# A change to a kernel

A Trainium2 kernel in raw Bass for eight cores. Each change is traced through the code before it is run; then its result is given, and at the end why.

## The inputs

From the reference program:

~~~python
kernel_name = 'mk_conv_preact_d2_conv_nhwc256_80073b'
_drawn_inputs = setup_inputs
def setup_inputs(seed: int = 0):
    np.random.seed(seed)
    _w = jnp.asarray
    def _rec_inputs():
        import jax
        import jax.numpy as jnp
        _gk = jax.random.key(seed)
        x = -0.000125 + 0.9999 * jax.random.normal(jax.random.fold_in(_gk, 1), (8, 128, 128, 256), jnp.float32)
        return x
    x = _rec_inputs()
    def _L0_conv_setup():
        import jax, jax.numpy as jnp
        import numpy as np
        B, H, W, C = (8, 128, 128, 256)
        key = jax.random.key(seed)
        k1, k2 = jax.random.split(key)
        x = jax.random.normal(k1, (B, H, W, C), dtype=jnp.float32)
        gamma = jax.random.normal(k2, (), dtype=jnp.float32)
        return {'x': x, 'gamma': gamma}
    _L0_conv_all = _L0_conv_setup()
    _L0_conv_in = {k: v for k, v in _L0_conv_all.items() if k in ('gamma', )}
    del _L0_conv_all
    def _L1_conv_setup():
        import jax, jax.numpy as jnp
        import numpy as np
        B, H, W, C = (32, 64, 64, 256)
        CROP = 48
        ITER_N = 5
        def _conv2d_same(y, w, b):
            out = jax.lax.conv_general_dilated(y, w, window_strides=(1, 1), padding='SAME', dimension_numbers=('NHWC', 'HWIO', 'NHWC'))
            return out + b
        key = jax.random.key(seed)
        k0, k1, k2 = jax.random.split(key, 3)
        x = jax.random.normal(k0, (B, H, W, C), dtype=jnp.float32)
        w1 = jax.random.normal(k1, (3, 3, C, C), dtype=jnp.float32) * 0.02
        b1 = jnp.zeros((C,), dtype=jnp.float32)
        w2 = jax.random.normal(k2, (3, 3, C, C), dtype=jnp.float32) * 0.02
        b2 = jnp.zeros((C,), dtype=jnp.float32)
        return {'x': x, 'w1': w1, 'b1': b1, 'w2': w2, 'b2': b2}
    _L1_conv_all = _L1_conv_setup()
    _L1_conv_in = {k: v for k, v in _L1_conv_all.items() if k in ('w1', 'b1', 'w2', 'b2', )}
    del _L1_conv_all
    return {
        "x": x,
        "L0_conv_gamma": _L0_conv_in["gamma"],
        "L1_conv_w1": _L1_conv_in["w1"],
        "L1_conv_b1": _L1_conv_in["b1"],
        "L1_conv_w2": _L1_conv_in["w2"],
        "L1_conv_b2": _L1_conv_in["b2"],
    }
def setup_inputs(seed=0):
    import zlib
    import numpy as np
    out = dict(_drawn_inputs(seed))
    spreads = {'L1_conv_b1': (0.0, 0.8), 'L1_conv_b2': (0.0, 0.3)}
    factors = {'L1_conv_w1': 200.0, 'L1_conv_w2': 8.0}
    for name, (base, spread) in spreads.items():
        noise = np.random.default_rng([zlib.crc32(name.encode()), seed]).standard_normal(out[name].shape)
        drawn = base * np.exp(spread * noise) if base else spread * noise
        out[name] = jnp.asarray(drawn.astype(out[name].dtype))
    for name, factor in factors.items():
        out[name] = (out[name] * factor).astype(out[name].dtype)
    return out
~~~

## The kernel

This version passes the check below. Parts that the changes do not touch are left out, as marked.

~~~python
import concourse.bass as bass
from concourse import mybir
from contextlib import ExitStack
f32 = mybir.dt.float32
f16 = mybir.dt.float16
ALU = mybir.AluOpType
ACT = mybir.ActivationFunctionType
AX = mybir.AxisListType
CORES = 8
H, W_, C = 128, 128, 256
N = H * W_
P = 128
KB = C // P
GN = C // 32
NG = C // GN
EPS = 1e-5
CROP = 48
CR0 = (H - CROP) // 2
M = CROP * CROP
NJ = M // C
MAXNEG = -3.0e38
NT = W_
CT = 8
AG = 4
GROUPS = NT // AG
HL = 4
H_AHEAD, L_AHEAD = 3, 2
CROP_CHUNKS = list(range(CR0 // CT, (CR0 + CROP) // CT))
OTHER_CHUNKS = [c for c in range(NT // CT) if c not in CROP_CHUNKS]
CHUNK_ORDER = [0, 5, 1, 6, 2, 7, 3, 8, 4, 9, 11, 10, 12, 13, 14, 15]
GROUP_ORDER = [c * (CT // AG) + i for c in CHUNK_ORDER for i in range(CT // AG)]
LOADS = [(g * AG, AG) for g in GROUP_ORDER[:4]] + [(c * CT, CT) for c in CHUNK_ORDER[2:]]
LOAD_OF = [0, 1, 2, 3] + [2 + g // 2 for g in range(4, GROUPS)]
CROP_GROUPS = [g for g in range(GROUPS) if GROUP_ORDER[g] * AG // CT in CROP_CHUNKS]
RING_PAIRS = [GROUP_ORDER[g] * (AG // 2) + i for g in range(GROUPS - HL, GROUPS) for i in range(AG // 2)]
OTHER_PAIRS = [c * (CT // 2) + i for c in OTHER_CHUNKS for i in range(CT // 2) if c * (CT // 2) + i not in RING_PAIRS]
CROP_PAIRS = [c * (CT // 2) + i for c in CROP_CHUNKS for i in range(CT // 2)]
DVE_SUMS = tuple(g for g in range(GROUPS) if (g * 9) // 16 != (g * 9 + 9) // 16 and g < 28)
PE_SUMS = tuple(g for g in range(GROUPS) if g not in DVE_SUMS)
FOLD_AFTER = 28
QUADRANT = 32
UNIT_ROWS = 9
UNITS = [(r, min(UNIT_ROWS, CROP - r)) for r in range(0, CROP, UNIT_ROWS)]
CROPMM = [(u, m) for u in range(len(UNITS)) for m in range(KB)]
CB = 3
TP_BANKS = ("TP0", "TP1")
GRAM_BANKS, CROP_BANKS, COV_BANKS = TP_BANKS + ("G0", "G1"), TP_BANKS + ("MAT",), TP_BANKS + ("ROW",)
MAX_BANKS = GRAM_BANKS + ("COL",)
ROOT_BANKS = TP_BANKS + ("ROW", "MAT")
CHAIN = [("asm", "RRRRRR", GRAM_BANKS), ("rank", "RRTT", MAX_BANKS), ("max", "TT", MAX_BANKS), ("sw", "E", TP_BANKS),
         ("crop", "EEE", CROP_BANKS), ("cov", "EE", TP_BANKS), ("casm", "EE", COV_BANKS), ("norm", "TTT", ROOT_BANKS)]
CHAIN += [(f"n{i}", "TTT", ROOT_BANKS) for i in range(6)] + [(f"v{i}", "TTE" if i < 3 else "TE", ROOT_BANKS) for i in range(4)]
CHAIN += [("w1", "EE", ROOT_BANKS), ("w2", "EE", ROOT_BANKS), ("gate", "EE", ROOT_BANKS), ("last", "EE", ROOT_BANKS)]
def steps_of(chain):
    n, plan, kinds = 0, {}, {"R": 0, "T": 0, "E": 0}
    for stage, kinds_here, _ in chain:
        plan[stage] = []
        for kind in kinds_here:
            plan[stage].append((n, kind, kinds[kind]))
            n, kinds[kind] = n + 1, kinds[kind] + 1
    assert kinds["R"] == len(RING_PAIRS) and kinds["T"] == len(OTHER_PAIRS), kinds
    return plan, kinds["E"]
STEPS, EARLY = steps_of(CHAIN)
ALL_STEPS = [step for stage, *_ in CHAIN for step in STEPS[stage]]
def banks_of(chain):
    used, bank_of, before = {}, [], []
    for stage, _, banks in chain:
        for n, _, _ in STEPS[stage]:
            bank = min(banks, key=lambda b: used.get(b, -1))
            bank_of.append(bank)
            before.append(used.get(bank))
            used[bank] = n
    return bank_of, before
BANK_OF, BANK_BEFORE = banks_of(CHAIN)
LAST_R, LAST_T = (max(i for stage in ("asm", "rank", "max") for _, k, i in STEPS[stage] if k == kind) for kind in "RT")
EARLY_PAIRS = (RING_PAIRS + OTHER_PAIRS)[:EARLY]
LATE_PAIRS = CROP_PAIRS + (RING_PAIRS + OTHER_PAIRS)[EARLY:]
WARM_UP = 24
OBANKS = 6
DVE_EARLY = 4
POOL_EARLY = EARLY - DVE_EARLY
LATE_STORES = [2] * ((len(LATE_PAIRS) - 2) // 2) + [1, 1]
def filling(**steps):
    def fill(stage):
        for n, kind, i in STEPS[stage]:
            if kind in steps:
                steps[kind](n, i)
    return fill
def build(nc, x, gamma, w1, b1, w2, b2, out):
    x_rows = x.rearrange("b h w c -> (b h) w c")
    out_rows = out.rearrange("b h w c -> (b h) w c")
    tap1, tap2 = [w[1, 1, :, :].rearrange("(k p) n -> p k n", p=P) for w in (w1, w2)]
    ctx = ExitStack()
    with ctx:
        def sb(name, shape, dt=f32):
            return ctx.enter_context(nc.sbuf_tensor(name, shape, dt))
        def sem(name):
            return ctx.enter_context(nc.semaphore(name))
        xs = sb("xs", [P, NT, C])
        parts = sb("parts", [P, KB * NJ * 2 * C], f16)
        hl = parts[:, 0:HL * AG * 2 * C].rearrange("p (s t c) -> p s t c", s=HL, t=AG)
        ghl = parts[:, :].rearrange("p (k j a c) -> p k j a c", k=KB, j=NJ, a=2)
        accp, accd = sb("accp", [P, AG * C]), sb("accd", [P, AG * C])
        e0, e1 = sb("e0", [P, 2 * C]), sb("e1", [P, 3 * P])
        dgm = sb("dgm", [P, KB, 2, P])
        ident, onesf = sb("ident", [P, P]), sb("onesf", [P, P])
        ident16 = sb("ident16", [P, P], f16)
        ident2 = sb("ident2", [P, 2, P])
        ones16, share = sb("ones16", [P, QUADRANT], f16), sb("share", [P, P])
        i15 = sb("i15", [P, KB, C])
        mask = sb("mask", [P, KB, NG])
        nhalf, half = sb("nhalf", [P, KB]), sb("half", [P, 1])
        vecol = sb("vecol", [P, KB])
        w1c, w2c = sb("w1c", [P, KB, C]), sb("w2c", [P, KB, C])
        b1c, b2c = sb("b1c", [P, KB]), sb("b2c", [P, KB])
        gam = sb("gam", [P, 1])
        gst, gst1 = sb("gst", [P, 2, NG]), sb("gst1", [P, 2, NG])
        sqm, ve = sb("sqm", [P, NG]), sb("ve", [P, NG])
        dgr = sb("dgr", [P, KB, P])
        nm_row, s_row, ns_row = sb("nm_row", [P, C]), sb("s_row", [P, C]), sb("ns_row", [P, C])
        bz_row, beta, unused = sb("bz_row", [P, C]), sb("beta", [P, C]), sb("unused", [P, C])
        alpha = sb("alpha", [P, C])
        c0 = sb("c0", [P, NG])
        picks = sb("picks", [P, 2, KB, NG])
        mcol, nmcol, shcol, r0col = (sb(n, [P, KB]) for n in ("mcol", "nmcol", "shcol", "r0col"))
# ... lines 126 to 131 left out
        scores_v, V_v, Q_v = (sb(n, [P, KB, C + 1]) for n in ("scores", "V", "Q"))
        scores, V, Q = (m[:, :, 0:C] for m in (scores_v, V_v, Q_v))
        Sc, dgW = (sb(n, [P, KB, C]) for n in ("Sc", "dgW"))
        g32 = sb("g32", [P, CB, UNIT_ROWS * CROP])
        gsum = sb("gsum", [P, KB, C])
        td, trs, tr, itr, trm, sq, ss = (sb(n, [P, 2]) for n in (
            "td", "trs", "tr", "itr", "trm", "sq", "ss"))
        A_v = accp[:, 0:KB * (C + 1)].rearrange("p (k c) -> p k c", k=KB)
# ... lines 140 to 144 left out
        def bank(name):
            return ctx.enter_context(nc.psum_tensor(name, [P, 2 * C], f32))
        G0, G1, ROW, MAT, COL, X0 = (bank(n) for n in ("G0", "G1", "ROW", "MAT", "COL", "X0"))
        TP = [bank(f"TP{i}") for i in range(2)]
# ... lines 149 to 153 left out
        C_H, C_Z, C_TR, C_V = 0, 2, 4, 8
        x_in = [sem(f"x_in{i}") for i in range(len(LOADS))]
        weights_in, small_in = sem("weights_in"), sem("small_in")
        pool_const, dve_const = sem("pool_const"), sem("dve_const")
        h_done, l_done, gram_read = sem("h_done"), sem("l_done"), sem("gram_read")
        accd_done = sem("accd_done")
        t_done, hT_done, lT_done = sem("t_done"), sem("hT_done"), sem("lT_done")
        r_done, r_copied = sem("r_done"), sem("r_copied")
# ... lines 162 to 165 left out
        column_moved = sem("column_moved")
        o_done, late_done = sem("o_done"), sem("late_done")
        stored_late, stored_early = sem("stored_late"), sem("stored_early")
        t16_done, t16_copied = sem("t16_done"), sem("t16_copied")
        early_ps, early_done = sem("early_ps"), sem("early_done")
        scaled_pool, shifted_pool = sem("scaled_pool"), sem("shifted_pool")
        scaled_dve, shifted_dve = sem("scaled_dve"), sem("shifted_dve")
# ... lines 173 to 177 left out
        def groups(row):
            return row.rearrange("p (g d) -> p g d", d=GN)
        def spread(cols):
            return cols.rearrange("p (g a) -> p g a", a=1).broadcast_to([P, NG, GN])
        def diag_blocks(k):
            blocks = (e0, e1)[k][:, :].rearrange("p (b c) -> p b c", c=P)
            return blocks[:, 1:3, :] if k else blocks[:, 0:3:2, :]
        def both_rows(row):
            return row[:, :].rearrange("p (a c) -> p a c", a=1).broadcast_to([P, 2, C])
        def split_x(q):
            both = xs[:, 2 * q:2 * q + 2, :].bitcast(f16)
            return both[:, :, 0:C], both[:, :, C:2 * C]
        def ns_bank(i, product, m, columns):
            return ns_ring[(2 * (2 * i + product) + m) % 3][:, 0:columns]
        def part(k, a):
            return xs[:, :, :].bitcast(f16)[:, :, (2 * a + k) * P:(2 * a + k + 1) * P]
        def parts_read(g):
            before = sum(c <= g for c in CROP_GROUPS)
            return (t16_done, before * (AG // 2)) if g in CROP_GROUPS else (gram_read, g + 1 - before)
        def group_x(g):
            t0 = GROUP_ORDER[g] * AG
            return xs[:, t0:t0 + AG, :]
        @block.sync
        def _(sp):
            for i, (t0, n) in enumerate(LOADS):
                sp.dma_start(xs[:, t0:t0 + n, :], x_rows[:, t0:t0 + n, :]).then_inc(x_in[i], 16)
                if i == 7:
                    sp.dma_start(w1c[:, :, :], tap1).then_inc(weights_in, 16)
                    sp.dma_start(w2c[:, :, :], tap2).then_inc(weights_in, 16)
                    sp.dma_start(b1c[:, :], b1.rearrange("(k p) -> p k", p=P),
                                 allow_slow_non_contiguous=True).then_inc(small_in, 16)
                    sp.dma_start(b2c[:, :], b2.rearrange("(k p) -> p k", p=P),
                                 allow_slow_non_contiguous=True).then_inc(small_in, 16)
                    sp.dma_start(gam[:, :], gamma.rearrange("(a n) -> a n", a=1).broadcast_to([P, 1])).then_inc(small_in, 16)
            done = 0
            for n in LATE_STORES:
                done += n
                sp.wait_ge(late_done, done)
                t0 = 2 * LATE_PAIRS[done - n]
                sp.dma_start(out_rows[:, t0:t0 + 2 * n, :], xs[:, t0:t0 + 2 * n, :]).then_inc(stored_late, 16)
            sp.wait_ge(stored_late, 16 * len(LATE_STORES))
            sp.wait_ge(stored_early, 16 * (EARLY // 2))
        @block.gpsimd
        def _(pool):
            g = nc.gpsimd
            g.memset(ident[:, :], 0.0)
            g.memset(ones16[:, :], 1.0)
            g.memset(share[:, :], 1.0 / QUADRANT)
            g.memset(onesf[:, :], 1.0)
            g.memset(mask[:, :, :], 1.0)
            g.memset(nhalf[:, :], -0.5)
            g.memset(half[:, :], 0.5).then_inc(pool_const, 1)
            pool.wait_ge(pool_const, 1)
            g.affine_select(out=ident[:, :], in_=ident[:, :], compare_op=ALU.not_equal, fill=1.0, base=0,
                            pattern=[[-1, P]], channel_multiplier=1).then_inc(pool_const, 1)
            g.affine_select(out=mask[:, :, :], in_=mask[:, :, :], compare_op=ALU.is_ge, fill=0.0, base=0,
                            pattern=[[P, KB], [-GN, NG]], channel_multiplier=1).then_inc(pool_const, 1)
            pool.wait_ge(pool_const, 3)
            g.affine_select(out=mask[:, :, :], in_=mask[:, :, :], compare_op=ALU.is_ge, fill=0.0, base=GN - 1,
                            pattern=[[-P, KB], [GN, NG]], channel_multiplier=-1).then_inc(pool_const, 1)
            pool.wait_ge(e["ve"], 1)
            g.tensor_tensor(r0col[:, :], vecol[:, :], nhalf[:, :], ALU.pow).then_inc(e["r0"], 1)
            pool.wait_ge(e["wsph"], 1)
            g.tensor_tensor(wsp[:, :, 1, :], Wm[:, :, :], wsp[:, :, 0, :], ALU.subtract).then_inc(e["wsp"], 1)
            pool.wait_ge(e["ve1"], 1)
            g.tensor_tensor(r1col[:, :], vecol[:, :], nhalf[:, :], ALU.pow).then_inc(e["r1"], 1)
            pool.wait_ge(e["trm"], 1)
            g.tensor_tensor(sq[:, 0:1], trm[:, 0:1], half[:, :], ALU.pow).then_inc(e["sq"], 1)
            for i, P_next in enumerate((scores_v, V_v)):
                pool.wait_ge(mat_act, 3 * i + 1)
                pool.wait_ge(mat_dve, 3 * i + 1)
                g.tensor_copy(P_next[:, :, C:C + 1], Q_v[:, :, C:C + 1]).then_inc(column_moved, 1)
            pool.wait_ge(e["beta"], 1)
            for i, q in enumerate(EARLY_PAIRS[:POOL_EARLY]):
                pool.wait_ge(early_done, i + 1)
                dst = xs[:, 2 * q:2 * q + 2, :]
                g.tensor_tensor(dst, dst, both_rows(alpha), ALU.mult).then_inc(scaled_pool, 1)
                pool.wait_ge(scaled_pool, i + 1)
                g.tensor_tensor(dst, dst, both_rows(beta), ALU.add).then_inc(shifted_pool, 1)
        @block.scalar
        def _(act):
            copy = lambda o, i: nc.scalar.activation(o, i, ACT.Copy)
            def t_step(n, i):
                q = OTHER_PAIRS[i]
                act.wait_ge(t_done, i + 1)
                copy(split_x(q)[0], step_banks[BANK_OF[n]][:, :].rearrange("p (t c) -> p t c", t=2)).then_inc(hT_done, 1)
            def e_step(n, i):
                q = EARLY_PAIRS[i]
                act.wait_ge(early_ps, i + 1)
                copy(xs[:, 2 * q:2 * q + 2, :], step_banks[BANK_OF[n]][:, :].rearrange("p (t c) -> p t c", t=2)).then_inc(early_done, 1)
            def r_step(n, i):
                t0 = 2 * RING_PAIRS[i]
                act.wait_ge(r_done, i + 1)
                copy(xs[:, t0:t0 + 2, :].bitcast(f16),
                     step_banks[BANK_OF[n]][:, :].bitcast(f16).rearrange("p (t c) -> p t c", t=2)).then_inc(r_copied, 1)
            fill = filling(R=r_step, T=t_step, E=e_step)
            def crop_t(gr):
                if gr not in CROP_GROUPS:
                    return
                act.wait_ge(l_done, gr + 1)
                if gr in DVE_SUMS:
                    act.wait_ge(accd_done, DVE_SUMS.index(gr) + 2)
                for j in range(AG // 2):
                    i = CROP_GROUPS.index(gr) * (AG // 2) + j
                    t0 = GROUP_ORDER[gr] * AG + 2 * j
                    act.wait_ge(t16_done, i + 1)
                    copy(xs[:, t0:t0 + 2, :].bitcast(f16),
                         TP[i % 2][:, :].bitcast(f16).rearrange("p (t c) -> p t c", t=2)).then_inc(t16_copied, 1)
            for gr in range(GROUPS):
                act.wait_ge(x_in[LOAD_OF[gr]], 16)
                if gr >= HL:
                    act.wait_ge(*parts_read(gr - HL))
                copy(hl[:, gr % HL, :, 0:C], group_x(gr)).then_inc(h_done, 1)
                crop_t(gr - H_AHEAD)
            for gr in range(GROUPS - H_AHEAD, GROUPS):
                crop_t(gr)
            act.wait_ge(e["psum_done"], 1)
            copy(accp[:, 0:2 * C], ROW[:, :]).then_inc(e["psum_read"], 1)
            act.wait_ge(e["gram"], 1)
            copy(e0[:, :], G0[:, :]).then_inc(e["e0"], 1)
            act.wait_ge(l_done, GROUPS)
            act.wait_ge(e["fold_d"], 1)
            fill("asm")
# ... lines 301 to 333 left out
            for i, P_next in enumerate((P1m, P2m, P3m)):
# ... lines 335 to 339 left out
                for m in range(KB):
                    act.wait_ge(mat_ps, 4 * i + 3 + m)
                    copy(P_next[:, m, :], ns_bank(i, 1, m, C)).then_inc(mat_act, 1)
                fill(f"n{2 * i + 1}")
            for st in ("v0", "v1", "v2", "v3", "w1"):
# ... lines 345 to 349 left out
            act.wait_ge(e["wfh"], 1)
            copy(wf[:, :, 0, :], V[:, :, :]).then_inc(e["wf"], 1)
            fill("last")
            for i in range(POOL_EARLY, EARLY, 2):
                act.wait_ge(shifted_dve, i - POOL_EARLY + 2)
                t0 = 2 * EARLY_PAIRS[i]
                act.dma_start(out_rows[:, t0:t0 + 4, :], xs[:, t0:t0 + 4, :]).then_inc(stored_early, 16)
            for i in range(0, POOL_EARLY, 2):
                act.wait_ge(shifted_pool, i + 2)
                t0 = 2 * EARLY_PAIRS[i]
                act.dma_start(out_rows[:, t0:t0 + 4, :], xs[:, t0:t0 + 4, :]).then_inc(stored_early, 16)
        @block.vector
        def _(dve):
            v = nc.vector
            tt, ts, stt, cp = v.tensor_tensor, v.tensor_scalar, v.scalar_tensor_tensor, v.tensor_copy
            links, turn = [0], [0]
            def link(ins):
                links[0] += 1
                ins.then_inc(link_sem, 1)
                dve.wait_ge(link_sem, links[0])
            def t_step(n, i):
                h, l = split_x(OTHER_PAIRS[i])
                dve.wait_ge(hT_done, i + 1)
                tt(l, step_banks[BANK_OF[n]][:, :].rearrange("p (t c) -> p t c", t=2), h, ALU.subtract).then_inc(lT_done, 1)
            fill = filling(T=t_step)
            def column(dst, per_group):
                pick = picks[:, turn[0]]
                turn[0] = 1 - turn[0]
                link(tt(pick, mask[:, :, :],
                        per_group.rearrange("p (a g) -> p a g", a=1).broadcast_to([P, KB, NG]), ALU.mult))
                return v.reduce_sum(dst, pick, AX.X)
            def row_to_column(col, row):
                return [v.tensor_tensor_reduce(out=unused[:, k * P:(k + 1) * P], in0=row[:, k * P:(k + 1) * P], in1=ident[:, :],
                                               scale=1.0, scalar=0.0, op0=ALU.mult, op1=ALU.add, accum_out=col[:, k:k + 1])
                        for k in range(KB)]
# ... lines 385 to 395 left out
            def whole():
                for k, piece in enumerate((e0, e1)):
                    last = tt(Sc[:, k, :], piece[:, 0:C], halves[k][:, 0:C], ALU.add)
                return last
# ... lines 400 to 409 left out
            for gr in range(GROUPS):
                x_g = group_x(gr)
                dve.wait_ge(h_done, gr + 1)
                if gr >= HL:
                    dve.wait_ge(*parts_read(gr - HL))
                tt(hl[:, gr % HL, :, C:2 * C], x_g, hl[:, gr % HL, :, 0:C], ALU.subtract).then_inc(l_done, 1)
                if gr in DVE_SUMS:
                    dve.wait_ge(x_in[LOAD_OF[gr]], 16)
                    dve.wait_ge(accd_done, DVE_SUMS.index(gr) + 1)
                    acc = accd[:, :].rearrange("p (t c) -> p t c", t=AG)
                    tt(acc, acc, x_g, ALU.add).then_inc(accd_done, 1)
                if gr == FOLD_AFTER:
                    dve.wait_ge(accd_done, len(DVE_SUMS) + 1)
                    link(tt(accd[:, 0:2 * C], accd[:, 0:2 * C], accd[:, 2 * C:4 * C], ALU.add))
                    tt(accd[:, 0:C], accd[:, 0:C], accd[:, C:2 * C], ALU.add).then_inc(e["fold_d"], 1)
            pieces("gram", ("e0", "e1", "u0", "u1"))
            for k in range(KB):
# ... lines 427 to 545 left out
            def vector_in(make):
                mv[0] += 1
                dve.wait_ge(mv_ps, mv[0])
                make(COL[:, C_V + KB * mv[0]:C_V + KB * (mv[0] + 1)]).then_inc(mv_in, 1)
            def plain(dst):
                return lambda ps: cp(vec[:, dst, :], ps)
            def by_t(dst, src):
                def make(ps):
                    link(ts(hid[:, 0, :], src, 1.5, None, ALU.mult))
                    return stt(out=vec[:, dst, :], in0=ps, scalar=-0.5, in1=hid[:, 0, :], op0=ALU.mult, op1=ALU.add)
                return make
# ... lines 557 to 604 left out
            link(tt(beta[:, :], alpha[:, :], bz_row[:, :], ALU.mult))
            tt(groups(beta[:, :]), groups(beta[:, :]), spread(c0[:, :]), ALU.add).then_inc(e["beta"], 1)
            fill("w2")
            fill("gate")
            dve.wait_ge(e["wf"], 1)
            dve.wait_ge(e["wfh"], 1)
            tt(wf[:, :, 1, :], V[:, :, :], wf[:, :, 0, :], ALU.subtract).then_inc(e["q"], 1)
            dve.wait_ge(e["beta"], 1)
            dve.wait_ge(early_done, EARLY)
            for i, q in enumerate(LATE_PAIRS):
                if i < DVE_EARLY:
                    dst = xs[:, 2 * EARLY_PAIRS[POOL_EARLY + i]:2 * EARLY_PAIRS[POOL_EARLY + i] + 2, :]
                    tt(dst, dst, both_rows(alpha), ALU.mult).then_inc(scaled_dve, 1)
                dve.wait_ge(o_done, i + 1)
                tt(xs[:, 2 * q:2 * q + 2, :], obanks[i % OBANKS][:, :].rearrange("p (t c) -> p t c", t=2),
                   both_rows(beta), ALU.add).then_inc(late_done, 1)
                if i < DVE_EARLY:
                    dve.wait_ge(scaled_dve, i + 1)
                    tt(dst, dst, both_rows(beta), ALU.add).then_inc(shifted_dve, 1)
        @block.tensor
        def _(pe):
            mm = nc.tensor.matmul
            def free_bank(n):
                before = BANK_BEFORE[n]
                if before is not None:
                    _, kind, i = ALL_STEPS[before]
                    pe.wait_ge(dict(R=r_copied, T=lT_done, E=early_done)[kind], i + 1)
                elif BANK_OF[n] in ("TP0", "TP1"):
                    pe.wait_ge(t16_copied, len(CROP_PAIRS))
            def t_step(n, i):
                q = OTHER_PAIRS[i]
                free_bank(n)
                for t in range(2):
                    for k in range(KB):
                        last = nc.tensor.transpose(step_banks[BANK_OF[n]][:, (KB * t + k) * P:(KB * t + k + 1) * P],
                                                   xs[:, 2 * q + t, k * P:(k + 1) * P], ident[:, :])
                last.then_inc(t_done, 1)
            def r_step(n, i):
                gr, j = GROUPS - HL + i // (AG // 2), i % (AG // 2)
                free_bank(n)
# ... lines 645 to 648 left out
                last.then_inc(r_done, 1)
            def product(ps, q, w):
                terms = [(a, k, b) for k in range(KB) for a, b in ((0, 0), (0, 1), (1, 0))]
                for t in range(2):
                    for j, (a, k, b) in enumerate(terms):
                        last = mm(ps[:, t * C:(t + 1) * C], part(k, a)[:, 2 * q + t, :], w[:, k, b, :],
                                  start=(j == 0), stop=(j + 1 == len(terms)))
                return last
            def e_step(n, i):
                free_bank(n)
                if i < len(RING_PAIRS):
                    pe.wait_ge(r_copied, i + 1)
                else:
                    pe.wait_ge(lT_done, i - len(RING_PAIRS) + 1)
                product(step_banks[BANK_OF[n]], EARLY_PAIRS[i], wsp).then_inc(early_ps, 1)
            fill = filling(R=r_step, T=t_step, E=e_step)
            def mat(ps, lhs, rhs, ready=lambda k: None):
                for k in range(KB):
                    ready(k)
                    last = [mm(ps[m], lhs[:, k, m * P:(m + 1) * P], rhs[:, k, :], start=(k == 0), stop=(k == KB - 1))
                            for m in range(KB)]
                return last
# ... lines 671 to 676 left out
            def row_of(ps, lhs, rhs):
                for k in range(KB):
                    last = mm(ps, lhs(k), rhs(k), start=(k == 0), stop=(k == KB - 1))
                return last
# ... lines 681 to 700 left out
            for gr in range(GROUPS):
                pe.wait_ge(l_done, gr + 1)
                if gr in PE_SUMS:
                    for t in range(AG):
                        last = mm(ROW[QUADRANT * t:QUADRANT * (t + 1), :], ones16[:, :], hl[:, gr % HL, t, :],
                                  start=(gr == PE_SUMS[0]), stop=(gr == PE_SUMS[-1]))
                    if gr == PE_SUMS[-1]:
                        last.then_inc(e["psum_done"], 1)
                for t in range(AG):
                    h = hl[:, gr % HL, t, :]
                    io = dict(start=(gr == 0 and t == 0), stop=(gr == GROUPS - 1 and t == AG - 1))
                    mm(G0[:, :], h[:, 0:P], h, **io)
                    last = mm(G1[:, 0:3 * P], h[:, P:C], h[:, P:2 * C], **io)
                if gr in CROP_GROUPS:
                    for j in range(AG // 2):
                        i = CROP_GROUPS.index(gr) * (AG // 2) + j
                        if i >= 2:
                            pe.wait_ge(t16_copied, i - 1)
                        ps = TP[i % 2][:, :].bitcast(f16)
                        for b in range(8):
                            last = nc.tensor.transpose(ps[:, b * P:(b + 1) * P],
                                                       hl[:, gr % HL, 2 * j + b // 4, (b % 4) * P:(b % 4 + 1) * P], ident16[:, :])
                        last.then_inc(t16_done, 1)
                else:
                    last.then_inc(gram_read if gr + 1 < GROUPS else e["gram"], 1)
            pe.wait_ge(e["fold_d"], 1)
            pe.wait_ge(e["psum_read"], 1)
            mm(ROW[:, 0:C], onesf[:, :], accd[:, 0:C], start=True, stop=False)
            mm(ROW[:, 0:C], share[:, :], accp[:, 0:C], start=False, stop=False)
            mm(ROW[:, 0:C], share[:, :], accp[:, C:2 * C], start=False, stop=True).then_inc(e["sums"], 1)
            transposed_pieces(("e0", "e1", "u0")).then_inc(e["S"], 1)
            pe.wait_ge(e["dgm"], 2)
# ... lines 733 to 745 left out
            def crop_product(i):
                u, m = CROPMM[i]
                row, rows = UNITS[u]
                ps = crop_banks[i % CB][:, 0:rows * CROP].rearrange("p (w h) -> p w h", h=rows)
                if i >= CB:
                    pe.wait_ge(g32_done, i - CB + 1)
                terms = [(k, w, a) for k in range(KB) for w, a in ((0, 0), (1, 0), (0, 1))]
                for j, (k, w, a) in enumerate(terms):
                    src = part(k, a)[:, CR0:CR0 + CROP, CR0 + row:CR0 + row + rows]
                    last = mm(ps, wsp[:, k, w, m * P:(m + 1) * P], src, start=(j == 0), stop=(j + 1 == len(terms)))
                last.then_inc(crop_ps, 1)
            pe.wait_ge(e["wsp"], 1)
            pe.wait_ge(t16_copied, len(CROP_PAIRS))
            fill("sw")
            pe.wait_ge(e["Q"], 1)
            row_of(MAT[:, 0:C], lambda k: onesf[:, :], lambda k: Q[:, k, :]).then_inc(e["qrow"], 1)
            crop_product(0)
            pe.wait_ge(r_copied, LAST_R + 1)
            pe.wait_ge(lT_done, LAST_T + 1)
            pe.wait_ge(e["shw_read"], 1)
            row_of(ROW[:, 0:C], lambda k: stat[:, 0, k, :], lambda k: Wm[:, k, :]).then_inc(e["mw"], 1)
            for i in range(1, len(CROPMM)):
                crop_product(i)
            fill("crop")
            pe.wait_ge(gs_done, len(CROPMM))
            row_of(ROW[:, 0:C], lambda k: onesf[:, :], lambda k: gsum[:, k, :]).then_inc(e["srow_ps"], 1)
            pe.wait_ge(gl_done, len(CROPMM))
            for i in range(NJ * KB):
                j, k = divmod(i, KB)
# ... lines 775 to 792 left out
            def column(i):
                return lambda k: vec[:, i, k:k + 1]
# ... lines 795 to 802 left out
                def b_ready(k):
                    pe.wait_ge((mat_act, mat_dve)[k], 3 * i + 1)
# ... lines 805 to 822 left out
            pe.wait_ge(weights_in, 2 * 16)
            matvec(C_H, w1c, column(0)).then_inc(e["h1ps"], 1)
            fill("w1")
            pe.wait_ge(small_in, 3 * 16)
            pe.wait_ge(e["hb"], 1)
            matvec(C_Z, w2c, lambda k: hid[:, 1, k:k + 1]).then_inc(e["z"], 1)
            fill("w2")
            row_from_diagonal("dga", COL[:, C:2 * C], "alpha")
            fill("gate")
            fill("last")
            pe.wait_ge(e["q"], 1)
            pe.wait_ge(lT_done, len(OTHER_PAIRS))
            for i, q in enumerate(LATE_PAIRS):
                if i == obanks.index(ROW):
                    pe.wait_ge(early_done, EARLY)
                if i >= OBANKS:
                    pe.wait_ge(late_done, i - OBANKS + 1)
                product(obanks[i % OBANKS], q, wf).then_inc(o_done, 1)
_INS = ["x", "L0_conv_gamma", "L1_conv_w1", "L1_conv_b1", "L1_conv_w2", "L1_conv_b2"]
def kernel(**inputs):
    import numpy as _np
    import concourse.bacc as _bacc
    from concourse import mybir as _mybir
    from concourse.bass_utils import run_bass_kernel_spmd as _run
    nc = _bacc.Bacc("TRN2", target_bir_lowering=False, num_devices=CORES)
    arrays, args = {}, []
    for name in _INS:
        a = _np.ascontiguousarray(inputs[name])
# ... lines 851 to 854 left out
        args.append(nc.dram_tensor(f"in_{name}", shape, _mybir.dt.from_np(a.dtype), kind="ExternalInput").ap())
    args.append(nc.dram_tensor("out_0", (1, H, W_, C), f32, kind="ExternalOutput").ap())
# ... lines 857 to 861 left out
~~~

## The check

Each version is built for the chip and then run in the instruction-level simulator with its race detector on. The run must end, and the outputs must be finite and agree with the reference within bounds. A version can fail by a data race, a semaphore race, a deadlock, NaN or inf, wrong values, a read of memory that it has not written, or a refusal by the build. The simulator fills memory that was never written with NaN and refuses most reads of bytes that still belong to an earlier tile. The race detector takes semaphore waits and drains, with what follows from them, as order. Queue order serves between TensorE's matmuls and transposes, except in the row-tile case below; on another engine it does not order a compute instruction's write after an earlier compute instruction's read, whatever the distance. It also counts as data races, when nothing orders them, two engines on one PSUM bank and 32-partition quadrant, reads included; two matmuls from different row tiles of one tiling mode into one bank and quadrant; and two Pool instructions in which different Q7 cores both read or both write the same 16 partitions, the cores being counted from each operand's start partition. A wait on an engine's compute instruction covers its earlier compute instructions. Most reads of SBUF or PSUM bytes last written under another tensor's name are refused, padding included.

## Change 1, to the kernel above

~~~diff
--- before.py
+++ after.py
@@ -24,18 +24,21 @@
 AG = 4
 GROUPS = NT // AG
 HL = 4
-H_AHEAD, L_AHEAD = 3, 2
+KEEP = 8
 CROP_CHUNKS = list(range(CR0 // CT, (CR0 + CROP) // CT))
 OTHER_CHUNKS = [c for c in range(NT // CT) if c not in CROP_CHUNKS]
-CHUNK_ORDER = [0, 5, 1, 6, 2, 7, 3, 8, 4, 9, 11, 10, 12, 13, 14, 15]
+CHUNK_ORDER = OTHER_CHUNKS + CROP_CHUNKS
 GROUP_ORDER = [c * (CT // AG) + i for c in CHUNK_ORDER for i in range(CT // AG)]
-LOADS = [(g * AG, AG) for g in GROUP_ORDER[:4]] + [(c * CT, CT) for c in CHUNK_ORDER[2:]]
-LOAD_OF = [0, 1, 2, 3] + [2 + g // 2 for g in range(4, GROUPS)]
-CROP_GROUPS = [g for g in range(GROUPS) if GROUP_ORDER[g] * AG // CT in CROP_CHUNKS]
+ALONE = (0, 1, 2, 3, GROUPS - 2, GROUPS - 1)
+LOADS = [(GROUP_ORDER[g] * AG, AG if g in ALONE else CT) for g in range(GROUPS) if g in ALONE or g % 2 == 0]
+LOAD_OF = [sum(i in ALONE or i % 2 == 0 for i in range(g + 1)) - 1 for g in range(GROUPS)]
+KEPT = range(GROUPS - HL - KEEP, GROUPS - HL)
 RING_PAIRS = [GROUP_ORDER[g] * (AG // 2) + i for g in range(GROUPS - HL, GROUPS) for i in range(AG // 2)]
-OTHER_PAIRS = [c * (CT // 2) + i for c in OTHER_CHUNKS for i in range(CT // 2) if c * (CT // 2) + i not in RING_PAIRS]
+OTHER_PAIRS = [c * (CT // 2) + i for c in OTHER_CHUNKS for i in range(CT // 2)]
 CROP_PAIRS = [c * (CT // 2) + i for c in CROP_CHUNKS for i in range(CT // 2)]
-DVE_SUMS = tuple(g for g in range(GROUPS) if (g * 9) // 16 != (g * 9 + 9) // 16 and g < 28)
+T_PAIRS, STAGED_PAIRS = OTHER_PAIRS[:4], OTHER_PAIRS[4:]
+STAGES = 4
+DVE_SUMS = tuple(range(1, 25, 2))
 PE_SUMS = tuple(g for g in range(GROUPS) if g not in DVE_SUMS)
 FOLD_AFTER = 28
 QUADRANT = 32
@@ -48,24 +51,28 @@
 MAX_BANKS = GRAM_BANKS + ("COL",)
 ROOT_BANKS = TP_BANKS + ("ROW", "MAT")
 CHAIN = [("asm", "RRRRRR", GRAM_BANKS), ("rank", "RRTT", MAX_BANKS), ("max", "TT", MAX_BANKS), ("sw", "E", TP_BANKS),
-         ("crop", "EEE", CROP_BANKS), ("cov", "EE", TP_BANKS), ("casm", "EE", COV_BANKS), ("norm", "TTT", ROOT_BANKS)]
-CHAIN += [(f"n{i}", "TTT", ROOT_BANKS) for i in range(6)] + [(f"v{i}", "TTE" if i < 3 else "TE", ROOT_BANKS) for i in range(4)]
-CHAIN += [("w1", "EE", ROOT_BANKS), ("w2", "EE", ROOT_BANKS), ("gate", "EE", ROOT_BANKS), ("last", "EE", ROOT_BANKS)]
+         ("crop", "SSEEE", CROP_BANKS), ("cov", "SSSSEE", TP_BANKS), ("casm", "SSSSEE", COV_BANKS), ("norm", "SS", ROOT_BANKS)]
+CHAIN += [(f"n{i}", "SSE", ROOT_BANKS) for i in range(6)] + [(f"v{i}", "SSE", ROOT_BANKS) for i in range(4)]
+CHAIN += [("w1", "SSEE", ROOT_BANKS), ("w2", "SSEE", ROOT_BANKS), ("gate", "EE", ROOT_BANKS), ("last", "EE", ROOT_BANKS)]
 def steps_of(chain):
-    n, plan, kinds = 0, {}, {"R": 0, "T": 0, "E": 0}
+    n, plan, kinds = 0, {}, {"R": 0, "T": 0, "E": 0, "S": 0}
     for stage, kinds_here, _ in chain:
         plan[stage] = []
         for kind in kinds_here:
             plan[stage].append((n, kind, kinds[kind]))
             n, kinds[kind] = n + 1, kinds[kind] + 1
-    assert kinds["R"] == len(RING_PAIRS) and kinds["T"] == len(OTHER_PAIRS), kinds
+    assert [kinds[k] for k in "RTS"] == [len(RING_PAIRS), len(T_PAIRS), len(STAGED_PAIRS)], kinds
     return plan, kinds["E"]
 STEPS, EARLY = steps_of(CHAIN)
 ALL_STEPS = [step for stage, *_ in CHAIN for step in STEPS[stage]]
 def banks_of(chain):
     used, bank_of, before = {}, [], []
     for stage, _, banks in chain:
-        for n, _, _ in STEPS[stage]:
+        for n, kind, _ in STEPS[stage]:
+            if kind == "S":
+                bank_of.append(None)
+                before.append(None)
+                continue
             bank = min(banks, key=lambda b: used.get(b, -1))
             bank_of.append(bank)
             before.append(used.get(bank))
@@ -73,11 +80,11 @@
     return bank_of, before
 BANK_OF, BANK_BEFORE = banks_of(CHAIN)
 LAST_R, LAST_T = (max(i for stage in ("asm", "rank", "max") for _, k, i in STEPS[stage] if k == kind) for kind in "RT")
-EARLY_PAIRS = (RING_PAIRS + OTHER_PAIRS)[:EARLY]
-LATE_PAIRS = CROP_PAIRS + (RING_PAIRS + OTHER_PAIRS)[EARLY:]
+EARLY_PAIRS = (T_PAIRS + CROP_PAIRS)[:EARLY]
+LATE_PAIRS = (T_PAIRS + CROP_PAIRS)[EARLY:] + STAGED_PAIRS
 WARM_UP = 24
 OBANKS = 6
-DVE_EARLY = 4
+DVE_EARLY = 8
 POOL_EARLY = EARLY - DVE_EARLY
 LATE_STORES = [2] * ((len(LATE_PAIRS) - 2) // 2) + [1, 1]
 def filling(**steps):
@@ -99,6 +106,15 @@
         xs = sb("xs", [P, NT, C])
         parts = sb("parts", [P, KB * NJ * 2 * C], f16)
         hl = parts[:, 0:HL * AG * 2 * C].rearrange("p (s t c) -> p s t c", s=HL, t=AG)
+        kept = sb("kept", [P, KEEP * AG * 2 * C], f16)
+        keep = kept[:, :].rearrange("p (s t c) -> p s t c", s=KEEP, t=AG)
+        stage = kept[:, 0:STAGES * AG * 2 * C].rearrange("p (s q t c) -> p s q t c", s=STAGES, q=AG // 2, t=2)
+        taken = [STAGES * AG * C]
+        def over(n):
+            words = kept[:, :].bitcast(f32)[:, taken[0]:taken[0] + n]
+            taken[0] += n
+            assert taken[0] <= KEEP * AG * C
+            return words
         ghl = parts[:, :].rearrange("p (k j a c) -> p k j a c", k=KB, j=NJ, a=2)
         accp, accd = sb("accp", [P, AG * C]), sb("accd", [P, AG * C])
         e0, e1 = sb("e0", [P, 2 * C]), sb("e1", [P, 3 * P])
@@ -111,15 +127,15 @@
         mask = sb("mask", [P, KB, NG])
         nhalf, half = sb("nhalf", [P, KB]), sb("half", [P, 1])
         vecol = sb("vecol", [P, KB])
-        w1c, w2c = sb("w1c", [P, KB, C]), sb("w2c", [P, KB, C])
+        w1c, w2c = (over(KB * C).rearrange("p (k c) -> p k c", k=KB) for _ in range(2))
         b1c, b2c = sb("b1c", [P, KB]), sb("b2c", [P, KB])
         gam = sb("gam", [P, 1])
         gst, gst1 = sb("gst", [P, 2, NG]), sb("gst1", [P, 2, NG])
         sqm, ve = sb("sqm", [P, NG]), sb("ve", [P, NG])
         dgr = sb("dgr", [P, KB, P])
-        nm_row, s_row, ns_row = sb("nm_row", [P, C]), sb("s_row", [P, C]), sb("ns_row", [P, C])
-        bz_row, beta, unused = sb("bz_row", [P, C]), sb("beta", [P, C]), sb("unused", [P, C])
-        alpha = sb("alpha", [P, C])
+        nm_row, s_row, ns_row = sb("nm_row", [P, C]), over(C), over(C)
+        bz_row, beta, unused = sb("bz_row", [P, C]), over(C), sb("unused", [P, C])
+        alpha = over(C)
         c0 = sb("c0", [P, NG])
         picks = sb("picks", [P, 2, KB, NG])
         mcol, nmcol, shcol, r0col = (sb(n, [P, KB]) for n in ("mcol", "nmcol", "shcol", "r0col"))
@@ -132,8 +148,8 @@
         scores_v, V_v, Q_v = (sb(n, [P, KB, C + 1]) for n in ("scores", "V", "Q"))
         scores, V, Q = (m[:, :, 0:C] for m in (scores_v, V_v, Q_v))
         Sc, dgW = (sb(n, [P, KB, C]) for n in ("Sc", "dgW"))
-        g32 = sb("g32", [P, CB, UNIT_ROWS * CROP])
-        gsum = sb("gsum", [P, KB, C])
+        g32 = over(CB * UNIT_ROWS * CROP).rearrange("p (b n) -> p b n", b=CB)
+        gsum = over(KB * C).rearrange("p (k c) -> p k c", k=KB)
         td, trs, tr, itr, trm, sq, ss = (sb(n, [P, 2]) for n in (
             "td", "trs", "tr", "itr", "trm", "sq", "ss"))
         A_v = accp[:, 0:KB * (C + 1)].rearrange("p (k c) -> p k c", k=KB)
@@ -166,7 +182,9 @@
         column_moved = sem("column_moved")
         o_done, late_done = sem("o_done"), sem("late_done")
         stored_late, stored_early = sem("stored_late"), sem("stored_early")
-        t16_done, t16_copied = sem("t16_done"), sem("t16_copied")
+        turned_kept = sem("turned_kept")
+        turned = [sem(f"turned{i}") for i in range(STAGES)]
+        sh_done, sl_done = sem("sh_done"), sem("sl_done")
         early_ps, early_done = sem("early_ps"), sem("early_done")
         scaled_pool, shifted_pool = sem("scaled_pool"), sem("shifted_pool")
         scaled_dve, shifted_dve = sem("scaled_dve"), sem("shifted_dve")
@@ -191,9 +209,12 @@
             return ns_ring[(2 * (2 * i + product) + m) % 3][:, 0:columns]
         def part(k, a):
             return xs[:, :, :].bitcast(f16)[:, :, (2 * a + k) * P:(2 * a + k + 1) * P]
-        def parts_read(g):
-            before = sum(c <= g for c in CROP_GROUPS)
-            return (t16_done, before * (AG // 2)) if g in CROP_GROUPS else (gram_read, g + 1 - before)
+        def half_of(g):
+            return keep[:, g - KEPT[0]] if g in KEPT else hl[:, g % HL]
+        def ring_before(g):
+            return g - HL - KEEP if g >= KEPT[-1] else g - HL
+        def staged(i):
+            return stage[:, (i // 2) % STAGES, i % 2]
         def group_x(g):
             t0 = GROUP_ORDER[g] * AG
             return xs[:, t0:t0 + AG, :]
@@ -202,13 +223,26 @@
             for i, (t0, n) in enumerate(LOADS):
                 sp.dma_start(xs[:, t0:t0 + n, :], x_rows[:, t0:t0 + n, :]).then_inc(x_in[i], 16)
                 if i == 7:
-                    sp.dma_start(w1c[:, :, :], tap1).then_inc(weights_in, 16)
-                    sp.dma_start(w2c[:, :, :], tap2).then_inc(weights_in, 16)
                     sp.dma_start(b1c[:, :], b1.rearrange("(k p) -> p k", p=P),
                                  allow_slow_non_contiguous=True).then_inc(small_in, 16)
                     sp.dma_start(b2c[:, :], b2.rearrange("(k p) -> p k", p=P),
                                  allow_slow_non_contiguous=True).then_inc(small_in, 16)
                     sp.dma_start(gam[:, :], gamma.rearrange("(a n) -> a n", a=1).broadcast_to([P, 1])).then_inc(small_in, 16)
+            for gr in KEPT:
+                t0 = GROUP_ORDER[gr] * AG
+                sp.wait_ge(l_done, gr + 1)
+                if gr in DVE_SUMS:
+                    sp.wait_ge(accd_done, DVE_SUMS.index(gr) + 2)
+                sp.dma_start_transpose(xs[:, t0:t0 + AG, :].bitcast(f16).rearrange("p t (b h) -> p (t b) h", h=P),
+                                       half_of(gr).rearrange("p t c -> p (t c)")).then_inc(turned_kept, 16)
+            sp.wait_ge(turned_kept, 16 * KEEP)
+            sp.dma_start(w1c, tap1).then_inc(weights_in, 16)
+            sp.dma_start(w2c, tap2).then_inc(weights_in, 16)
+            for s in range(len(STAGED_PAIRS) // 2):
+                t0 = 2 * STAGED_PAIRS[2 * s]
+                sp.wait_ge(sl_done, 2 * s + 2)
+                sp.dma_start_transpose(xs[:, t0:t0 + AG, :].bitcast(f16).rearrange("p t (b h) -> p (t b) h", h=P),
+                                       stage[:, s % STAGES].rearrange("p q t c -> p (q t c)")).then_inc(turned[s % STAGES], 16)
             done = 0
             for n in LATE_STORES:
                 done += n
@@ -270,27 +304,17 @@
                 act.wait_ge(r_done, i + 1)
                 copy(xs[:, t0:t0 + 2, :].bitcast(f16),
                      step_banks[BANK_OF[n]][:, :].bitcast(f16).rearrange("p (t c) -> p t c", t=2)).then_inc(r_copied, 1)
-            fill = filling(R=r_step, T=t_step, E=e_step)
-            def crop_t(gr):
-                if gr not in CROP_GROUPS:
-                    return
-                act.wait_ge(l_done, gr + 1)
-                if gr in DVE_SUMS:
-                    act.wait_ge(accd_done, DVE_SUMS.index(gr) + 2)
-                for j in range(AG // 2):
-                    i = CROP_GROUPS.index(gr) * (AG // 2) + j
-                    t0 = GROUP_ORDER[gr] * AG + 2 * j
-                    act.wait_ge(t16_done, i + 1)
-                    copy(xs[:, t0:t0 + 2, :].bitcast(f16),
-                         TP[i % 2][:, :].bitcast(f16).rearrange("p (t c) -> p t c", t=2)).then_inc(t16_copied, 1)
+            def s_step(n, i):
+                t0 = 2 * STAGED_PAIRS[i]
+                if i // 2 >= STAGES:
+                    act.wait_ge(turned[(i // 2) % STAGES], 16 * (i // 2 // STAGES))
+                copy(staged(i)[:, :, 0:C], xs[:, t0:t0 + 2, :]).then_inc(sh_done, 1)
+            fill = filling(R=r_step, T=t_step, E=e_step, S=s_step)
             for gr in range(GROUPS):
                 act.wait_ge(x_in[LOAD_OF[gr]], 16)
-                if gr >= HL:
-                    act.wait_ge(*parts_read(gr - HL))
-                copy(hl[:, gr % HL, :, 0:C], group_x(gr)).then_inc(h_done, 1)
-                crop_t(gr - H_AHEAD)
-            for gr in range(GROUPS - H_AHEAD, GROUPS):
-                crop_t(gr)
+                if gr >= HL and gr not in KEPT:
+                    act.wait_ge(gram_read, ring_before(gr) + 1)
+                copy(half_of(gr)[:, :, 0:C], group_x(gr)).then_inc(h_done, 1)
             act.wait_ge(e["psum_done"], 1)
             copy(accp[:, 0:2 * C], ROW[:, :]).then_inc(e["psum_read"], 1)
             act.wait_ge(e["gram"], 1)
@@ -350,14 +374,14 @@
             act.wait_ge(e["wfh"], 1)
             copy(wf[:, :, 0, :], V[:, :, :]).then_inc(e["wf"], 1)
             fill("last")
-            for i in range(POOL_EARLY, EARLY, 2):
-                act.wait_ge(shifted_dve, i - POOL_EARLY + 2)
-                t0 = 2 * EARLY_PAIRS[i]
-                act.dma_start(out_rows[:, t0:t0 + 4, :], xs[:, t0:t0 + 4, :]).then_inc(stored_early, 16)
             for i in range(0, POOL_EARLY, 2):
                 act.wait_ge(shifted_pool, i + 2)
                 t0 = 2 * EARLY_PAIRS[i]
                 act.dma_start(out_rows[:, t0:t0 + 4, :], xs[:, t0:t0 + 4, :]).then_inc(stored_early, 16)
+                if i % 4 == 2 and i // 2 < DVE_EARLY:
+                    act.wait_ge(shifted_dve, i // 2 + 1)
+                    t0 = 2 * EARLY_PAIRS[POOL_EARLY + i // 2 - 1]
+                    act.dma_start(out_rows[:, t0:t0 + 4, :], xs[:, t0:t0 + 4, :]).then_inc(stored_early, 16)
         @block.vector
         def _(dve):
             v = nc.vector
@@ -368,10 +392,14 @@
                 ins.then_inc(link_sem, 1)
                 dve.wait_ge(link_sem, links[0])
             def t_step(n, i):
-                h, l = split_x(OTHER_PAIRS[i])
+                h, l = split_x(T_PAIRS[i])
                 dve.wait_ge(hT_done, i + 1)
                 tt(l, step_banks[BANK_OF[n]][:, :].rearrange("p (t c) -> p t c", t=2), h, ALU.subtract).then_inc(lT_done, 1)
-            fill = filling(T=t_step)
+            def s_step(n, i):
+                t0 = 2 * STAGED_PAIRS[i]
+                dve.wait_ge(sh_done, i + 1)
+                tt(staged(i)[:, :, C:2 * C], xs[:, t0:t0 + 2, :], staged(i)[:, :, 0:C], ALU.subtract).then_inc(sl_done, 1)
+            fill = filling(T=t_step, S=s_step)
             def column(dst, per_group):
                 pick = picks[:, turn[0]]
                 turn[0] = 1 - turn[0]
@@ -410,9 +438,9 @@
             for gr in range(GROUPS):
                 x_g = group_x(gr)
                 dve.wait_ge(h_done, gr + 1)
-                if gr >= HL:
-                    dve.wait_ge(*parts_read(gr - HL))
-                tt(hl[:, gr % HL, :, C:2 * C], x_g, hl[:, gr % HL, :, 0:C], ALU.subtract).then_inc(l_done, 1)
+                if gr >= HL and gr not in KEPT:
+                    dve.wait_ge(gram_read, ring_before(gr) + 1)
+                tt(half_of(gr)[:, :, C:2 * C], x_g, half_of(gr)[:, :, 0:C], ALU.subtract).then_inc(l_done, 1)
                 if gr in DVE_SUMS:
                     dve.wait_ge(x_in[LOAD_OF[gr]], 16)
                     dve.wait_ge(accd_done, DVE_SUMS.index(gr) + 1)
@@ -612,15 +640,16 @@
             dve.wait_ge(e["beta"], 1)
             dve.wait_ge(early_done, EARLY)
             for i, q in enumerate(LATE_PAIRS):
-                if i < DVE_EARLY:
-                    dst = xs[:, 2 * EARLY_PAIRS[POOL_EARLY + i]:2 * EARLY_PAIRS[POOL_EARLY + i] + 2, :]
+                j = i // 4
+                dst = xs[:, 2 * EARLY_PAIRS[min(POOL_EARLY + j, EARLY - 1)]:2 * EARLY_PAIRS[min(POOL_EARLY + j, EARLY - 1)] + 2, :]
+                if i % 4 == 1 and j < DVE_EARLY:
                     tt(dst, dst, both_rows(alpha), ALU.mult).then_inc(scaled_dve, 1)
+                if i % 4 == 3 and j < DVE_EARLY:
+                    dve.wait_ge(scaled_dve, j + 1)
+                    tt(dst, dst, both_rows(beta), ALU.add).then_inc(shifted_dve, 1)
                 dve.wait_ge(o_done, i + 1)
                 tt(xs[:, 2 * q:2 * q + 2, :], obanks[i % OBANKS][:, :].rearrange("p (t c) -> p t c", t=2),
                    both_rows(beta), ALU.add).then_inc(late_done, 1)
-                if i < DVE_EARLY:
-                    dve.wait_ge(scaled_dve, i + 1)
-                    tt(dst, dst, both_rows(beta), ALU.add).then_inc(shifted_dve, 1)
         @block.tensor
         def _(pe):
             mm = nc.tensor.matmul
@@ -629,10 +658,8 @@
                 if before is not None:
                     _, kind, i = ALL_STEPS[before]
                     pe.wait_ge(dict(R=r_copied, T=lT_done, E=early_done)[kind], i + 1)
-                elif BANK_OF[n] in ("TP0", "TP1"):
-                    pe.wait_ge(t16_copied, len(CROP_PAIRS))
             def t_step(n, i):
-                q = OTHER_PAIRS[i]
+                q = T_PAIRS[i]
                 free_bank(n)
                 for t in range(2):
                     for k in range(KB):
@@ -656,10 +683,8 @@
                 return last
             def e_step(n, i):
                 free_bank(n)
-                if i < len(RING_PAIRS):
-                    pe.wait_ge(r_copied, i + 1)
-                else:
-                    pe.wait_ge(lT_done, i - len(RING_PAIRS) + 1)
+                if i < len(T_PAIRS):
+                    pe.wait_ge(lT_done, i + 1)
                 product(step_banks[BANK_OF[n]], EARLY_PAIRS[i], wsp).then_inc(early_ps, 1)
             fill = filling(R=r_step, T=t_step, E=e_step)
             def mat(ps, lhs, rhs, ready=lambda k: None):
@@ -702,27 +727,16 @@
                 pe.wait_ge(l_done, gr + 1)
                 if gr in PE_SUMS:
                     for t in range(AG):
-                        last = mm(ROW[QUADRANT * t:QUADRANT * (t + 1), :], ones16[:, :], hl[:, gr % HL, t, :],
+                        last = mm(ROW[QUADRANT * t:QUADRANT * (t + 1), :], ones16[:, :], half_of(gr)[:, t, :],
                                   start=(gr == PE_SUMS[0]), stop=(gr == PE_SUMS[-1]))
                     if gr == PE_SUMS[-1]:
                         last.then_inc(e["psum_done"], 1)
                 for t in range(AG):
-                    h = hl[:, gr % HL, t, :]
+                    h = half_of(gr)[:, t, :]
                     io = dict(start=(gr == 0 and t == 0), stop=(gr == GROUPS - 1 and t == AG - 1))
                     mm(G0[:, :], h[:, 0:P], h, **io)
                     last = mm(G1[:, 0:3 * P], h[:, P:C], h[:, P:2 * C], **io)
-                if gr in CROP_GROUPS:
-                    for j in range(AG // 2):
-                        i = CROP_GROUPS.index(gr) * (AG // 2) + j
-                        if i >= 2:
-                            pe.wait_ge(t16_copied, i - 1)
-                        ps = TP[i % 2][:, :].bitcast(f16)
-                        for b in range(8):
-                            last = nc.tensor.transpose(ps[:, b * P:(b + 1) * P],
-                                                       hl[:, gr % HL, 2 * j + b // 4, (b % 4) * P:(b % 4 + 1) * P], ident16[:, :])
-                        last.then_inc(t16_done, 1)
-                else:
-                    last.then_inc(gram_read if gr + 1 < GROUPS else e["gram"], 1)
+                last.then_inc(gram_read if gr + 1 < GROUPS else e["gram"], 1)
             pe.wait_ge(e["fold_d"], 1)
             pe.wait_ge(e["psum_read"], 1)
             mm(ROW[:, 0:C], onesf[:, :], accd[:, 0:C], start=True, stop=False)
@@ -755,10 +769,11 @@
                     last = mm(ps, wsp[:, k, w, m * P:(m + 1) * P], src, start=(j == 0), stop=(j + 1 == len(terms)))
                 last.then_inc(crop_ps, 1)
             pe.wait_ge(e["wsp"], 1)
-            pe.wait_ge(t16_copied, len(CROP_PAIRS))
             fill("sw")
             pe.wait_ge(e["Q"], 1)
             row_of(MAT[:, 0:C], lambda k: onesf[:, :], lambda k: Q[:, k, :]).then_inc(e["qrow"], 1)
+            pe.wait_ge(turned_kept, 16 * KEEP)
+            pe.wait_ge(r_copied, len(RING_PAIRS))
             crop_product(0)
             pe.wait_ge(r_copied, LAST_R + 1)
             pe.wait_ge(lT_done, LAST_T + 1)
@@ -831,8 +846,10 @@
             fill("gate")
             fill("last")
             pe.wait_ge(e["q"], 1)
-            pe.wait_ge(lT_done, len(OTHER_PAIRS))
             for i, q in enumerate(LATE_PAIRS):
+                if q in STAGED_PAIRS:
+                    s = STAGED_PAIRS.index(q) // 2
+                    pe.wait_ge(turned[s % STAGES], 16 * (s // STAGES + 1))
                 if i == obanks.index(ROW):
                     pe.wait_ge(early_done, EARLY)
                 if i >= OBANKS:
@@ -844,7 +861,7 @@
     import concourse.bacc as _bacc
     from concourse import mybir as _mybir
     from concourse.bass_utils import run_bass_kernel_spmd as _run
-    nc = _bacc.Bacc("TRN2", target_bir_lowering=False, num_devices=CORES)
+    nc = _bacc.Bacc("TRN2", target_bir_lowering=False, num_devices=CORES, dynamic_dma_scratch_size=1024)
     arrays, args = {}, []
     for name in _INS:
         a = _np.ascontiguousarray(inputs[name])
~~~

### Trace

1. The hunks, in the diff's order.
 - Constants: `KEEP = 8`, crop chunks moved last, new `LOADS`, `LOAD_OF`, `KEPT`, `T_PAIRS`, `STAGED_PAIRS` and `DVE_SUMS`.
 - `CHAIN`: new S steps without a bank, new E counts; `EARLY_PAIRS`, `LATE_PAIRS` and `DVE_EARLY` change.
 - SBUF: new `kept`, viewed as `keep`, `stage` and the `over(n)` pieces: `w1c`, `w2c`, `s_row`, `ns_row`, `beta`, `alpha`, `g32`, `gsum`.
 - Semaphores: `t16_*` go; `turned_kept`, `turned[0..3]`, `sh_done`, `sl_done` arrive.
 - SP: weight loads move behind DMA transposes of the kept groups; staged transposes follow.
 - ACT and DVE: crop copies go, `s_step` arrives, ring waits use `ring_before`.
 - ACT stores and the DVE late loop are re-interleaved.
 - PE: crop transposes go; waits on `turned_kept`, `r_copied` and `turned[...]` arrive.
 - Builder: `dynamic_dma_scratch_size=1024`.

2. Counts. Crop chunks are 5..10, so `CHUNK_ORDER` puts 20 groups first and crop groups at 20..31. `KEPT = range(20, 28)`; the ring pairs come from groups 28..31, 8 pairs. S steps: crop 2, cov 4, casm 4, norm 2, n 12, v 8, w1 2, w2 2 = 36. `OTHER_PAIRS` has 40, minus 4 gives 36. T is 4 and R is 8, so the assertion holds. E: 1+3+2+2+6+4+2+2+2+2 = 26.

3. Stores. `POOL_EARLY` is 18, giving 9 stores. The DVE branch runs at i = 2, 6, 10, 14, giving 4, with waits on `shifted_dve` of 2, 4, 6, 8. The total 13 equals `EARLY // 2`. `LATE_PAIRS` has 2 + 36 = 38, and `LATE_STORES` sums to 18·2 + 2 = 38. In the DVE loop j reaches 7 at i = 29 and 31, within 38. These numbers agree.

4. Loads. `ALONE` is 0..3, 30, 31. `LOADS` has 6 + 13 = 19 entries. Group 4 gets `LOAD_OF` 4, group 5 gets 4, group 30 gets 17, group 31 gets 18. Every group waits for the load that brings it.

5. Space. `kept` is 8·4·512·2 = 32768 bytes. The `over` pieces take 512+512+256·4+1296+512 = 3856 words from 4096, at most 8192, so the inner assertion holds at 7952. They remove 15424 bytes of other tensors, and the scratch falls from 16384 to 1024 if that parameter sets it. The net growth is about 1984 bytes. The rest of the total lies in lines left out and cannot be formed. No DMA in the printed lines is issued from Pool.

6. Transpose operands. `half_of(gr)` is [128, 2048] f16. The destination is `xs[:, t0:t0+4, :]` seen as f16 [128, 16, 128]. Block 4t+b receives columns of half b, where b = 2a+k, which is what `part(k, a)` reads. The Trainium skill, on DMA transpose, asks for HWDGE, a 2-byte dtype, an SBUF destination and a partition count that is a multiple of 16; all hold. All such transposes are issued from SP, so one stream is in use.

7. Does a kept transpose overwrite x before its readers finish? It waits `l_done >= gr+1`, which follows `h_done`, and for groups 21 and 23 `accd_done` at index+2 (12 and 13). Those are the ACT, DVE and sum reads. Even groups have sums on PE from the halves, not from xs. Closed.

8. Ring reuse. Group 28 uses `hl` slot 0, last held by group 16. `ring_before(28)` = 28-12 = 16, so the wait is `gram_read >= 17`. Group 31 waits 20, for group 19. Group 4 waits 1. For non-kept groups below 27, `g - HL` is correct. Each slot is released by its PE reader.

9. Kept slots at first write: groups 20..27 fill `keep[0..7]` with no earlier user in those bytes, so ACT and DVE need no wait on PE. A consequence: the last PE count that DVE requires before `l_done` reaches 28 is at group 19, `gram_read >= 16`, covering PE groups 0..15. ACT's last is the same.

10. Who else writes `kept`? One keep slot is 1024 f32 words. `taken` starts at 4·4·256 = 4096, so `w1c` is words 4096..4607 and `w2c` 4608..5119. Both lie exactly in `keep[4]`, the halves of group 24. The writing lines are `sp.dma_start(w1c, tap1)` and `sp.dma_start(w2c, tap2)`, after `sp.wait_ge(turned_kept, 16 * KEEP)`.
 Readers of `keep[4]`: DVE, the SP transpose of group 24, and PE through `mm(G0[:, :], h[:, 0:P], h, **io)`, the G1 product, and the ROW sum, since 24 is in `PE_SUMS`.
 The `turned_kept` wait covers the transpose read, and through `l_done` it covers DVE and ACT. Does it cover PE's reads?

11. SP's waits up to that point are `l_done` 21..28, `accd_done` 12 and 13, and `turned_kept` 128. `accd_done` comes from DVE (its initial increment is in lines left out). By step 9, `l_done` 28 implies only PE groups 0..15. PE's group 24 increments `gram_read` to 25, and neither SP nor anything SP waits on before the weight loads asks for more than 16. The transposes are DMAs and wait on nothing from PE. So the weight DMA's write of `keep[4]` and PE's matmul reads of group 24 are unordered. On an adverse schedule the Gram products would also take weight bytes. Before the change `w1c` and `w2c` were tensors of their own.

12. The remaining pieces. `s_row` and `ns_row` are words 5120..5631, in `keep[5]`, and `beta` and `alpha` follow; their first writes lie mostly in lines left out. `stage` covers `keep[0..3]`. ACT's first `s_step` trips wait on no `turned` semaphore, but PE waits `turned_kept` before `crop_product(0)`. Whether ACT's crop fill follows a PE crop increment is in lines left out.

13. Staged cycle. s = 0..17 uses `turned[s % 4]`; ACT's i = 8 waits `turned[0] >= 16`, and PE's s = 17 waits `turned[1] >= 80`, five transposes. Only one increment per semaphore is in flight, since reuse of a slot waits for it. E steps 4 and up overwrite crop pairs by ACT only after `early_ps`, which PE issues after the crop products. No cycle appears.

14. Weighing: the counts, shapes and transpose layout hold. The fault shown by printed lines is the weight load into `keep[4]` against PE's reads of group 24, an unordered pair on every schedule as a detector of waits sees it. It is met early, at the end of the Gram phase. Other overlays may add to it but are not needed. The expected result is a data race report.

Verdict before the run: it fails with a data race (chance of passing: 5 in 100).

### Result

The version failed with a data race.

~~~text
RaceCondition: Single-core race (core 0)
WRITE(kept) without proper synchronization with prior op READ(kept) which is PE instruction #269, but this WRITE is only synchronized with PE instructions through #184. The current op is SDMA packets on HWDGE queue of SP (qSPDynamicHW) engines 0,1,2,3,4,5,6,7,8,9,10,11,12,13,14,15 (#30 on engine 0).
Prior Instruction I-1504 :  PE Matmult out=[dt.float32@G0_set:[[512, 128], [1, 512]]] in=[dt.float16@kept_set+8192:[[16384, 128], [1, 512]], dt.float16@kept_set+8192:[[16384, 128], [1, 128]]] start_tensor_calc=False stop_tensor_calc=False tile_size=(128, 128) tile_position=(0, 0) 
Current Instruction I-93 :  SP DMACopy wait:S[turned_kept]>=128 out=[dt.float32@kept_set+4096:[[8192, 128], [256, 2], [1, 256]]] in=[dt.float32@in_L1_conv_w1_set+262144:[[256, 128], [32768, 2], [1, 256]]] queue=qSPDynamicHW mode=Copy oob_is_err=True cce_op=AluOpType.bypass single_packet=False ant_dge_precooked=True  update:S[weights_in]+=16
~~~

## Trying a fix

Step 11: I-93 is the `w1c` load, waiting only `turned_kept` >= 128; I-1504 is PE's G1 matmul on `keep[4]`. PE order reaches #184, not #269. SP needs `gram_read` >= 28. Likely same slip: ACT and DVE reusing `kept` without `turned_kept`; both need that wait.

~~~diff
--- before.py
+++ after.py
@@ -237,4 +237,5 @@
                                        half_of(gr).rearrange("p t c -> p (t c)")).then_inc(turned_kept, 16)
             sp.wait_ge(turned_kept, 16 * KEEP)
+            sp.wait_ge(gram_read, KEPT[-1] + 1)
             sp.dma_start(w1c, tap1).then_inc(weights_in, 16)
             sp.dma_start(w2c, tap2).then_inc(weights_in, 16)
@@ -321,4 +322,5 @@
             copy(e0[:, :], G0[:, :]).then_inc(e["e0"], 1)
             act.wait_ge(l_done, GROUPS)
+            act.wait_ge(turned_kept, 16 * KEEP)
             act.wait_ge(e["fold_d"], 1)
             fill("asm")
@@ -451,4 +453,6 @@
                     link(tt(accd[:, 0:2 * C], accd[:, 0:2 * C], accd[:, 2 * C:4 * C], ALU.add))
                     tt(accd[:, 0:C], accd[:, 0:C], accd[:, C:2 * C], ALU.add).then_inc(e["fold_d"], 1)
+            dve.wait_ge(turned_kept, 16 * KEEP)
+            dve.wait_ge(gram_read, KEPT[-1] + 1)
             pieces("gram", ("e0", "e1", "u0", "u1"))
             for k in range(KB):
~~~

A count of 28 on `gram_read` follows PE's reads of groups 20 to 27, so both weight loads come after them. The ACT and DVE waits put the `over` pieces and first stages after the eight transposes. Those transposes need only `l_done` and `accd_done`, so no cycle arises, and no space is added. The risk that remains is a second fault in left-out lines, or in the staged transposes, that this race hid. Chance of passing: 77 in 100.

The patched version passed the check.

The pass confirms that a `gram_read` wait before the weight loads closes the reported race; the patched version was not run on a chip. "I-1504 is PE's G1 matmul" is false: its output is `G0_set`. "SP needs `gram_read` >= 28" overstates: 25 covers group 24, the only one under `w1c` and `w2c`. The ACT and DVE waits rest on left-out lines, so "both need that wait" is not shown. The ACT wait also holds the R steps of `fill("asm")`, which do not touch `kept`.

## Why change 1 failed

The rule, from the code and the message, is that a wait orders only what its increments follow. In the kernel before the change `w1c` and `w2c` were tensors of their own. A chip is exposed too: the Trainium skill's architecture overview says engines synchronize only through semaphores, so weight bytes could enter the Gram sums if PE lags. That outcome was not run.

The trace in hindsight. The verdict before the first run was right, and steps 9 to 11 decided it. The pass of the patched version settles, for the check, step 5's unformed space total and step 13's cycle question. It does not answer step 12's doubts over the kernel as changed, since the patch put ACT and DVE behind the transposes as well. Steps 5, 11 and 12 leaned partly on left-out lines, but the verdict did not need them.

To carry over. When a tensor of its own becomes a piece of a reused buffer, list every engine and DMA that reads or writes the old bytes, and check that the new writer is ordered after the last access of each one, by its own waits or drains, or by what those already follow. Here the transposes' completion covered ACT and DVE but not PE's matmul reads.
